# A change to a kernel

A Trainium2 kernel in Tile. Each change is traced through the code before it is run; then its result is given, and at the end why.

## The inputs

From the reference program:

~~~python
kernel_name = 'mk_conv_attn_hybrid_d2_conv_nchw256_68f6f3'
~~~

The reference program's inputs, by name, type and shape:

~~~text
x: float32 [2, 256, 64, 64]
L0_conv_W_in: float32 [256, 512]
L0_conv_conv_w: float32 [256, 4]
L0_conv_conv_b: float32 [256]
L0_conv_W_x: float32 [256, 48]
L0_conv_W_dt: float32 [16, 256]
L0_conv_b_dt: float32 [256]
L0_conv_A_log: float32 [256, 16]
L0_conv_D: float32 [256]
L0_conv_W_out: float32 [256, 256]
L1_attn_ln_gamma: float32 [256]
L1_attn_ln_beta: float32 [256]
L1_attn_f_in_proj_w: float32 [1024, 256]
L1_attn_f_conv_w: float32 [512, 1, 4]
L1_attn_f_conv_b: float32 [512]
L1_attn_f_x_proj_w: float32 [48, 512]
L1_attn_f_dt_proj_w: float32 [512, 16]
L1_attn_f_dt_proj_b: float32 [512]
L1_attn_f_A_log: float32 [512, 16]
L1_attn_f_D: float32 [512]
L1_attn_f_out_proj_w: float32 [256, 512]
L1_attn_b_in_proj_w: float32 [1024, 256]
L1_attn_b_conv_w: float32 [512, 1, 4]
L1_attn_b_conv_b: float32 [512]
L1_attn_b_x_proj_w: float32 [48, 512]
L1_attn_b_dt_proj_w: float32 [512, 16]
L1_attn_b_dt_proj_b: float32 [512]
L1_attn_b_A_log: float32 [512, 16]
L1_attn_b_D: float32 [512]
L1_attn_b_out_proj_w: float32 [256, 512]
L1_ffn_Wr: float32 [256, 8]
L1_ffn_br: float32 [8]
L1_ffn_W1: float32 [8, 256, 256]
L1_ffn_b1: float32 [8, 256]
L1_ffn_g1: float32 [8, 256]
L1_ffn_be1: float32 [8, 256]
L1_ffn_m1: float32 [8, 256]
L1_ffn_v1: float32 [8, 256]
L1_ffn_W2: float32 [8, 256, 256]
L1_ffn_b2: float32 [8, 256]
L1_ffn_g2: float32 [8, 256]
L1_ffn_be2: float32 [8, 256]
L1_ffn_m2: float32 [8, 256]
L1_ffn_v2: float32 [8, 256]
L1_ffn_Wo: float32 [8, 256, 256]
L1_ffn_bo: float32 [8, 256]
~~~

## The kernel

This version passes the check below. Parts that the changes do not touch are left out, as marked.

~~~python
from contextlib import ExitStack
import concourse.bass as bass
import concourse.tile as tile
from concourse import mybir
from concourse.masks import make_identity
from concourse._compat import with_exitstack
F32 = mybir.dt.float32
AF = mybir.ActivationFunctionType
ALU = mybir.AluOpType
AX = mybir.AxisListType
P = 128
NB, C, L = 2, 256, 4096
KC = C // P
T = 512
# ... lines 15 to 40 stand in the diff
    mean_w = const.tile([P, P], F32, name="mean_w")
    nc.vector.memset(mean_w, 1.0 / C)
    one_col = const.tile([P, 1], F32, name="one_col")
    nc.vector.memset(one_col, 1.0)
    eps5 = const.tile([P, 1], F32, name="eps5")
# ... lines 46 to 54 stand in the diff
    def centred(pool, psp, x, tag):
        n = x.shape[2]
        ps = psp.tile([P, T], F32, tag="ps", name=f"mean_{tag}")
        for k in range(KC):
            nc.tensor.matmul(ps[:, :n], mean_w, x[:, k, :], start=(k == 0), stop=(k == KC - 1))
        cen = pool.tile([P, KC, T], F32, tag="cen", name=f"cen_{tag}")
        nc.vector.tensor_tensor(
            cen, x, ps.rearrange("p (o t) -> p o t", o=1).to_broadcast([P, KC, T]), ALU.subtract
        )
        sq = pool.tile([P, KC, T], F32, tag="sq", name=f"sq_{tag}")
        nc.scalar.activation(sq, cen, AF.Square)
        var = psp.tile([P, T], F32, tag="ps", name=f"var_{tag}")
        for k in range(KC):
            nc.tensor.matmul(var, mean_w, sq[:, k, :], start=(k == 0), stop=(k == KC - 1))
        return cen, sq, var
    def over_channels(t):
        return t.rearrange("p (o t) -> p o t", o=1).to_broadcast([P, KC, T])
# ... lines 72 to 86 stand in the diff
        nc.vector.tensor_scalar(
            blk8, g16.rearrange("p (g o) -> p g o", o=1).to_broadcast([P, P // 8, 8]),
# ... lines 89 to 178 stand in the diff
                rhs = ck["nx"][:, k, ::-1] if job.flip else ck["nx"][:, k, :]
                nc.tensor.matmul(
                    ps, job.w["in"][:, k, m * P : (m + 1) * P], rhs,
# ... lines 182 to 340 stand in the diff
        ps_o = st.enter_context(tc.tile_pool(name="ps_o", bufs=1, space=PSUM))
        psp = st.enter_context(tc.tile_pool(name="psm", bufs=4, space=PSUM))
        wr = mw.tile([P, KC, E], F32, name="wr")
        nc.sync.dma_start(wr, a["Wr"].rearrange("(k p) e -> p k e", p=P))
        br = mw.tile([1, E], F32, name="br")
        nc.sync.dma_start(br, a["br"])
        bn = mw.tile([P, 2, 5, E, KC], F32, name="bn")
        nc.sync.dma_start(bn, a["bn"])
        bo = mw.tile([E, C], F32, name="bo")
        nc.sync.dma_start(bo, a["bo"])
        we = {}
        for e in range(E):
            for name in ("W1", "W2", "Wo"):
                we[name, e] = mw.tile([P, KC, C], F32, name=f"{name}_{e}")
                nc.sync.dma_start(we[name, e], a[name][e].rearrange("(k p) n -> p k n", p=P))
        nc.vector.tensor_scalar(wr, wr, 1.0 / NB, None, ALU.mult)
# ... lines 357 to 359 left out
        nc.vector.tensor_copy(
            sel, ident[:E, :E].rearrange("p (e o) -> p e o", o=1).to_broadcast([E, E, P])
# ... lines 362 to 365 left out
        of = mw.tile([P, 2, E, KC], F32, name="of")
        rsqrt(sc, bn[:, :, M_V], eps3)
        nc.vector.tensor_tensor(sc, sc, bn[:, :, M_G], ALU.mult)
        nc.vector.tensor_tensor(of, bn[:, :, M_B], bn[:, :, M_M], ALU.subtract)
        nc.vector.tensor_tensor(of, of, sc, ALU.mult)
        nc.vector.tensor_tensor(of, of, bn[:, :, M_BE], ALU.add)
        def tokens(i):
# ... lines 373 to 383 stand in the diff
                n = mk.tile([P, KC, T], F32, tag="n", name=f"n_{i}{b}", bufs=4)
                nc.vector.tensor_tensor(n, cen, over_channels(r), ALU.mult)
                xs.append(x)
                ns.append(n)
            return xs, ns
        def route(i, ns):
            q = T // P
            ps = psp.tile([P, q, E], F32, tag="ps", name=f"lg_{i}")
            for t in range(q):
                nc.tensor.matmul(ps[:, t, :], ones_row, br, start=True, stop=False)
                for b in range(NB):
                    for k in range(KC):
                        nc.tensor.matmul(
                            ps[:, t, :], ns[b][:, k, t * P : (t + 1) * P], wr[:, k, :],
                            start=False, stop=(b == NB - 1 and k == KC - 1),
                        )
            mx = mk.tile([P, q], F32, tag="mx", name=f"mx_{i}")
            nc.vector.tensor_reduce(mx, ps, AX.X, ALU.max)
            w = mk.tile([P, q, E], F32, tag="w", name=f"w_{i}")
            wide = [P, q, E]
            nc.vector.tensor_tensor(
                w, ps, mx.rearrange("p (q o) -> p q o", o=1).to_broadcast(wide), ALU.subtract
            )
            nc.scalar.activation(w, w, AF.Exp)
            sm = mk.tile([P, q], F32, tag="sm", name=f"sm_{i}")
            nc.vector.tensor_reduce(sm, w, AX.X, ALU.add)
            nc.vector.reciprocal(sm, sm)
            nc.vector.tensor_tensor(
                w, w, sm.rearrange("p (q o) -> p q o", o=1).to_broadcast(wide), ALU.mult
            )
            pt = psp.tile([P, T], F32, tag="ps", name=f"wt_{i}")
            for t in range(q):
                nc.tensor.transpose(pt[:E, t * P : (t + 1) * P], w[:, t, :], ident)
# ... lines 417 to 419 left out
        def layer(x, w, l, e, tag):
            h = mk.tile([P, KC, T], F32, tag=f"h{l}", name=f"h{l}_{tag}")
            for m in range(KC):
                ps = psp.tile([P, T], F32, tag="ps", name=f"hp{l}_{tag}_{m}")
# ... lines 424 to 428 left out
                nc.scalar.activation(
                    h[:, m, :], ps, AF.Relu,
                    bias=of[:, l, e, m : m + 1], scale=sc[:, l, e, m : m + 1],
                )
            return h
        def prepare(i):
            xs, ns = tokens(i)
            return xs, ns, route(i, ns)
        ready = prepare(0)
        for i in range(NCH):
            xs, ns, wt = ready
# ... lines 440 to 445 left out
            for e in range(E):
                wps = psp.tile([P, T], F32, tag="ps", name=f"wb_{i}_{e}")
                nc.tensor.matmul(wps, sel[:, e, :], wt, start=True, stop=True)
                wb = mk.tile([P, T], F32, tag="wb", name=f"wbs_{i}_{e}")
                nc.vector.tensor_copy(wb, wps)
                h1 = [layer(ns[b], we["W1", e], 0, e, f"{i}_{e}_{b}") for b in range(NB)]
                h2 = [layer(h1[b], we["W2", e], 1, e, f"{i}_{e}_{b}") for b in range(NB)]
                for b in range(NB):
                    nc.vector.tensor_tensor(h2[b], h2[b], over_channels(wb), ALU.mult)
# ... lines 455 to 460 left out
                if e == E // 2 and i + 1 < NCH:
                    ready = prepare(i + 1)
            for b in range(NB):
                o = mk.tile([P, KC, T], F32, tag="o", name=f"o_{i}{b}")
                nc.vector.tensor_tensor(o, y[:, b], xs[b], ALU.add)
# ... lines 466 to 468 left out
def kernel(**inputs):
    import numpy as np
    import concourse.bacc as bacc
    from concourse.bass_utils import run_bass_kernel_spmd
    g = {k: np.asarray(v) for k, v in inputs.items()}
    def parts(v):
        v = v.reshape(-1, P, *v.shape[1:])
        return np.ascontiguousarray(np.swapaxes(v, 0, 1))
# ... lines 477 to 492 stand in the diff
        [parts(g["L1_attn_ln_gamma"]), parts(g["L1_attn_ln_beta"])], axis=1
    )
    ffn = {k[7:]: v for k, v in g.items() if k.startswith("L1_ffn_")}
    for k in ("Wr", "W1", "W2", "Wo", "bo"):
        arrays[k] = ffn[k]
    arrays["br"] = ffn["br"].reshape(1, E)
    bn = np.stack([np.stack([ffn[f"{n}{l}"] for n in ("b", "g", "be", "m", "v")]) for l in (1, 2)])
    arrays["bn"] = bn.reshape(2, 5, E, KC, P).transpose(4, 0, 1, 2, 3)
    arrays = {f"in_{k}": np.ascontiguousarray(v) for k, v in arrays.items()}
    nc = bacc.Bacc("TRN2", target_bir_lowering=False, num_devices=1)
    aps = {
        k[3:]: nc.dram_tensor(k, v.shape, mybir.dt.from_np(v.dtype), kind="ExternalInput").ap()
        for k, v in arrays.items()
    }
    out = nc.dram_tensor("out_0", (NB, C, L), F32, kind="ExternalOutput").ap()
    with tile.TileContext(nc) as tc:
        hybrid_kernel(tc, aps, out)
    r = run_bass_kernel_spmd(nc, [arrays], core_ids=[0])
    return r.results[0]["out_0"].reshape(g["x"].shape)
~~~

## The check

Each version is built for the chip and then run in the instruction-level simulator with its race detector on. The run must end, and the outputs must be finite and agree with the reference within bounds. A version can fail by a data race, a semaphore race, a deadlock, NaN or inf, wrong values, a read of memory that it has not written, or a refusal by the build. The simulator fills memory that was never written with NaN and refuses most reads of bytes that still belong to an earlier tile. Tile gives a tile its slot at its first write; tiles of one tag take their slots in the order in which the code first writes them, while other ready work may be reordered; a deadlock over slots is found when the kernel is built.

## Change 1, to the kernel above

~~~diff
--- before.py
+++ after.py
@@ -15,26 +15,37 @@
 NCH = L // T
 NS = 16
 DTR = 16
-XW = DTR + 2 * NS
+QN = NS // 2
 E = 8
 V_CW, V_CB, V_DB, V_D, V_A = 0, 4, 5, 6, 7
 NV = V_A + NS
 M_B, M_G, M_BE, M_M, M_V = range(5)
 class Scan:
-    def __init__(self, params, din, batch, layer, flip):
+    def __init__(self, params, w, din, batch, layer, flip):
         self.params, self.din, self.nj = params, din, din // P
         self.batch, self.layer, self.flip = batch, layer, flip
-        self.w = {}
+        self.w = w
     def cols(self, c):
         c = NCH - 1 - c if self.flip else c
         return slice(c * T, (c + 1) * T)
+class Slots:
+    def __init__(self):
+        self.at = {}
+    def put(self, slot, queue, fn):
+        self.at.setdefault((slot, queue), []).append(fn)
+    def run(self, slot, queue):
+        for fn in self.at.pop((slot, queue), []):
+            fn()
+    def drain(self, upto):
+        for slot in range(upto):
+            for queue in ("sp", "pe", "act", "dve", "pool"):
+                self.run(slot, queue)
 @with_exitstack
 def hybrid_kernel(ctx: ExitStack, tc: tile.TileContext, a: dict, out: bass.AP):
     nc = tc.nc
     PSUM = bass.MemoryType.PSUM
     DRAM = bass.MemoryType.DRAM
     const = ctx.enter_context(tc.tile_pool(name="const", bufs=1))
-    resid = ctx.enter_context(tc.tile_pool(name="resid", bufs=1))
     drp = ctx.enter_context(tc.tile_pool(name="drp", bufs=1, space=DRAM))
     ident = const.tile([P, P], F32, name="ident")
     make_identity(nc, ident)
@@ -46,9 +57,8 @@
     nc.vector.memset(eps5, 1e-5)
     eps10 = const.tile([P, 1], F32, name="eps10")
     nc.vector.memset(eps10, 1e-10)
-    xres = resid.tile([P, KC, L], F32, name="xres")
-    t_dram = drp.tile([P, KC, L], F32, name="t_dram")
-    n2_dram = drp.tile([P, NCH, KC, T], F32, name="n2_dram")
+    t_dram = [drp.tile([P, KC, L], F32, name=f"t_dram{b}") for b in range(NB)]
+    n2_dram = [drp.tile([P, NCH, KC, T], F32, name=f"n2_dram{b}") for b in range(NB)]
     def rsqrt(dst, src, eps, scale=1.0):
         nc.scalar.activation(dst, src, AF.Ln, bias=eps, scale=scale)
         nc.scalar.activation(dst, dst, AF.Exp, scale=-0.5)
@@ -72,15 +82,18 @@
     with ExitStack() as st:
         wp = st.enter_context(tc.tile_pool(name="wp", bufs=1))
         wk = st.enter_context(tc.tile_pool(name="wk", bufs=1))
-        wk2 = st.enter_context(tc.tile_pool(name="wk2", bufs=2))
-        lnp = st.enter_context(tc.tile_pool(name="lnp", bufs=1))
-        bcp = st.enter_context(tc.tile_pool(name="bcp", bufs=3))
+        bcp = st.enter_context(tc.tile_pool(name="bcp", bufs=4))
         bcd = st.enter_context(tc.tile_pool(name="bcd", bufs=2, space=DRAM))
-        hp = st.enter_context(tc.tile_pool(name="hp", bufs=3))
+        bqp = st.enter_context(tc.tile_pool(name="bqp", bufs=6))
         ps_y = st.enter_context(tc.tile_pool(name="ps_y", bufs=1, space=PSUM))
-        psp = st.enter_context(tc.tile_pool(name="psp", bufs=4, space=PSUM))
+        ps_d = st.enter_context(tc.tile_pool(name="ps_d", bufs=2, space=PSUM))
+        psp = st.enter_context(tc.tile_pool(name="psp", bufs=2, space=PSUM))
         lngb = const.tile([P, 2, KC], F32, name="lngb")
         nc.sync.dma_start(lngb, a["ln_gb"])
+        one_row = const.tile([P, 1], F32, name="one_row")
+        nc.sync.dma_start(one_row, a["one_row"])
+        half = const.tile([P, P], F32, name="half")
+        nc.vector.tensor_scalar(half, ident, 0.5, None, ALU.mult)
         blk8 = const.tile([P, P // 8, 8], F32, name="blk8")
         g16 = const.tile([P, P // 8], F32, name="g16")
         nc.vector.tensor_reduce(g16, ident.rearrange("p (g k) -> p g k", k=8), AX.X, ALU.add)
@@ -89,90 +102,141 @@
             1.0 / 8, None, ALU.mult,
         )
         blk8 = blk8.rearrange("p g k -> p (g k)")
-        def load_weights(job, tag):
+        def load_weights(job, tag, sl):
             nj, w = job.nj, job.w
-            w["in"] = wp.tile([P, KC, 2 * job.din], F32, tag="w_in", name=f"w_in_{tag}")
-            nc.sync.dma_start(w["in"], job.params["W_in"].rearrange("(k p) n -> p k n", p=P))
-            vec = wp.tile([P, nj, NV], F32, tag="vec", name=f"vec_{tag}", bufs=2)
-            nc.sync.dma_start(vec, job.params["vec"])
-            w["x"] = wp.tile([P, nj, XW], F32, tag="w_x", name=f"w_x_{tag}")
-            nc.sync.dma_start(w["x"], job.params["W_x"].rearrange("(j p) n -> p j n", p=P))
-            w["dt"] = wp.tile([DTR, job.din], F32, tag="w_dt", name=f"w_dt_{tag}")
-            nc.sync.dma_start(w["dt"], job.params["W_dt"])
-            w["out"] = wp.tile([P, nj, C], F32, tag="w_out", name=f"w_out_{tag}", bufs=2)
-            nc.sync.dma_start(w["out"], job.params["W_out"].rearrange("(j p) n -> p j n", p=P))
-            w["conv"] = wp.tile([P, nj, 4, P], F32, tag="w_conv", name=f"w_conv_{tag}")
-            w["d"] = wp.tile([P, nj, P], F32, tag="w_d", name=f"w_d_{tag}", bufs=2)
+            def load():
+                vec = wp.tile([P, nj, NV], F32, tag="vec", name=f"vec_{tag}", bufs=2)
+                nc.sync.dma_start(vec, job.params["vec"])
+                w["vec"] = vec
+                w["in"] = wp.tile([P, KC, 2 * job.din], F32, tag="w_in", name=f"w_in_{tag}")
+                nc.sync.dma_start(w["in"], job.params["W_in"].rearrange("(k p) n -> p k n", p=P))
+                w["x"] = wp.tile([P, nj, P], F32, tag="w_x", name=f"w_x_{tag}")
+                nc.sync.dma_start(w["x"], job.params["W_x"].rearrange("(j p) n -> p j n", p=P))
+                w["dt"] = wp.tile([P, job.din], F32, tag="w_dt", name=f"w_dt_{tag}")
+                nc.sync.dma_start(w["dt"], job.params["W_dt"])
+                w["out"] = wp.tile([P, nj, C], F32, tag="w_out", name=f"w_out_{tag}", bufs=2)
+                nc.sync.dma_start(
+                    w["out"], job.params["W_out"].rearrange("(j p) n -> p j n", p=P)
+                )
+            def small():
+                w["cb"] = wp.tile([P, nj], F32, tag="w_cb", name=f"w_cb_{tag}", bufs=2)
+                nc.scalar.mul(w["cb"], w["vec"][:, :, V_CB], 0.5)
+                w["a"] = wp.tile([P, nj, NS], F32, tag="w_a", name=f"w_a_{tag}", bufs=2)
+                nc.scalar.activation(w["a"], w["vec"][:, :, V_A:], AF.Exp)
+                nc.scalar.mul(w["a"], w["a"], -1.0)
+                w["conv"] = wp.tile([P, nj, 4, P], F32, tag="w_conv", name=f"w_conv_{tag}")
+                w["d"] = wp.tile([P, nj, P], F32, tag="w_d", name=f"w_d_{tag}", bufs=2)
+            def diagonals(j):
+                for k in range(4):
+                    nc.scalar.mul(w["conv"][:, j, k, :], half, w["vec"][:, j, V_CW + k : V_CW + k + 1])
+                nc.scalar.mul(w["d"][:, j, :], ident, w["vec"][:, j, V_D : V_D + 1])
+            sl.put(0, "sp", load)
+            sl.put(1, "act", small)
             for j in range(nj):
-                for k in range(4):
-                    nc.gpsimd.tensor_scalar(
-                        w["conv"][:, j, k, :], ident,
-                        vec[:, j, V_CW + k : V_CW + k + 1], 0.5, ALU.mult, ALU.mult,
-                    )
-                nc.gpsimd.tensor_scalar(
-                    w["d"][:, j, :], ident, vec[:, j, V_D : V_D + 1], 1.0, ALU.mult, ALU.mult
-                )
-            w["cb"] = wp.tile([P, nj], F32, tag="w_cb", name=f"w_cb_{tag}", bufs=2)
-            nc.vector.tensor_scalar(w["cb"], vec[:, :, V_CB], 0.5, None, ALU.mult)
-            w["a"] = wp.tile([P, nj, NS], F32, tag="w_a", name=f"w_a_{tag}", bufs=2)
-            nc.scalar.activation(w["a"], vec[:, :, V_A:], AF.Exp)
-            nc.vector.tensor_scalar(w["a"], w["a"], -1.0, None, ALU.mult)
-            w["vec"] = vec
-            job.h = wp.tile([P, NS, nj], F32, tag="h_state", name=f"h_state_{tag}", bufs=2)
-            job.xs = wk.tile([P, nj, T + 3], F32, tag="xs", name=f"xs_{tag}")
+                sl.put(1 + j, "act", lambda j=j: diagonals(j))
+        def start_job(job, tag):
+            job.h = wp.tile([P, NS, job.nj], F32, tag="h_state", name=f"h_state_{tag}", bufs=2)
+            job.xs = wk.tile([P, job.nj, T + 3], F32, tag="xs", name=f"xs_{tag}")
             nc.vector.memset(job.xs[:, :, 0:3], 0.0)
-        def group_norm(job, tag):
-            src = a["x"][job.batch].rearrange("(k p) l -> p k l", p=P)
-            st6 = lnp.tile([P, KC, NCH, nc.vector.BN_STATS_DIM], F32, tag="st6", name=f"st6_{tag}")
-            for c in range(NCH):
-                s = slice(c * T, (c + 1) * T)
-                nc.sync.dma_start(xres[:, :, s], src[:, :, s])
-                for k in range(KC):
-                    nc.vector.bn_stats(st6[:, k, c, :], xres[:, k, s])
-            mv = lnp.tile([P, KC, 2], F32, tag="mv", name=f"mv_{tag}")
+        def stats_of(b):
+            st6 = wp.tile([P, KC, NCH, nc.vector.BN_STATS_DIM], F32, tag="st6", name=f"st6_{b}")
+            return st6
+        def group_norm(st6, jobs_of, tag):
+            mv = wk.tile([P, KC, 2], F32, tag="mv", name=f"mv_{tag}")
             for k in range(KC):
                 nc.vector.bn_aggr(mv[:, k, :], st6[:, k, :, :].rearrange("p c s -> p (c s)"))
             mean, var = mv[:, :, 0], mv[:, :, 1]
             ps = psp.tile([P, T], F32, tag="ps", name=f"gm_{tag}")
             nc.tensor.matmul(ps[:, :KC], blk8, mean, start=True, stop=True)
-            dm = lnp.tile([P, KC], F32, tag="dm", name=f"dm_{tag}")
+            dm = wk.tile([P, KC], F32, tag="dm", name=f"dm_{tag}")
             nc.vector.tensor_tensor(dm, mean, ps[:, :KC], ALU.subtract)
             nc.vector.tensor_tensor(dm, dm, dm, ALU.mult)
             nc.vector.tensor_tensor(dm, dm, var, ALU.add)
             ps2 = psp.tile([P, T], F32, tag="ps", name=f"gv_{tag}")
             nc.tensor.matmul(ps2[:, :KC], blk8, dm, start=True, stop=True)
-            job.gs = wp.tile([P, KC], F32, tag="gn_s", name=f"gn_s_{tag}")
-            rsqrt(job.gs, ps2[:, :KC], eps5)
-            job.gb = wp.tile([P, KC], F32, tag="gn_b", name=f"gn_b_{tag}")
-            nc.vector.scalar_tensor_tensor(job.gb, ps[:, :KC], -1.0, job.gs, ALU.mult, ALU.mult)
-        def normed(job, c, tag):
+            gs = wp.tile([P, KC], F32, tag="gn_s", name=f"gn_s_{tag}", bufs=2)
+            rsqrt(gs, ps2[:, :KC], eps5)
+            gb = wp.tile([P, KC], F32, tag="gn_b", name=f"gn_b_{tag}", bufs=2)
+            nc.vector.scalar_tensor_tensor(gb, ps[:, :KC], -1.0, gs, ALU.mult, ALU.mult)
+            jobs_of.gs, jobs_of.gb = gs, gb
+        l0 = dict(W_in=a["l0_W_in"], W_x=a["l0_W_x"], W_dt=a["l0_W_dt"], W_out=a["l0_W_out"], vec=a["l0_vec"])
+        lf, lb = (
+            {k: a[f"{d}_{k}"] for k in ("W_in", "W_x", "W_dt", "W_out", "vec")} for d in "fb"
+        )
+        kinds = [(l0, {}, 256, 0, False), (lf, {}, 512, 1, False), (lb, {}, 512, 1, True)]
+        jobs = [Scan(p, w, d, b, layer, flip) for p, w, d, layer, flip in kinds for b in range(NB)]
+        steps = [(job, c) for job in jobs for c in range(NCH)]
+        cks = [{} for _ in steps]
+        tags = [f"{n}_{c}" for n in range(len(jobs)) for c in range(NCH)]
+        def norm(i, s0, sl):
+            (job, c), ck, tag = steps[i], cks[i], tags[i]
             s = job.cols(c)
-            nx = wk2.tile([P, KC, T], F32, tag="nx", name=f"nx_{tag}", bufs=3)
+            b = job.batch
+            def alloc():
+                ck["nx"] = wk.tile([P, KC, T], F32, tag="nx", name=f"nx_{tag}", bufs=2)
+            if job.flip:
+                def load():
+                    alloc()
+                    nc.sync.dma_start(ck["nx"], n2_dram[b][:, NCH - 1 - c, :, :])
+                sl.put(s0, "sp", load)
+                return
+            def load_x():
+                alloc()
+                ck["x"] = wk.tile([P, KC, T], F32, tag="x", name=f"x_{tag}")
+                src = t_dram[b] if job.layer else a["x"][b].rearrange("(k p) l -> p k l", p=P)
+                nc.sync.dma_start(ck["x"], src[:, :, s])
+            sl.put(max(s0 - 4, 0), "sp", load_x)
             if job.layer == 0:
+                def scale():
+                    for k in range(KC):
+                        nc.scalar.activation(
+                            ck["nx"][:, k, :], ck["x"][:, k, :], AF.Identity,
+                            bias=job.gb[:, k : k + 1], scale=job.gs[:, k : k + 1],
+                        )
+                sl.put(s0, "act", scale)
+                return
+            def mean():
+                ck["ps"] = psp.tile([P, T], F32, tag="ps", name=f"mean_{tag}")
                 for k in range(KC):
-                    nc.vector.tensor_scalar(
-                        nx[:, k, :], xres[:, k, s],
-                        job.gs[:, k : k + 1], job.gb[:, k : k + 1], ALU.mult, ALU.add,
-                    )
-            elif job.flip:
-                nc.sync.dma_start(nx, n2_dram[:, NCH - 1 - c, :, :])
-            else:
-                x = xres[:, :, s]
-                cen, n1, var = centred(lnp, psp, x, tag)
-                r1 = lnp.tile([P, T], F32, tag="r1", name=f"r1_{tag}")
-                rsqrt(r1, var, eps5)
-                r2 = lnp.tile([P, T], F32, tag="r2", name=f"r2_{tag}")
-                rsqrt(r2, var, eps10, scale=1.0 + 1e-5)
-                nc.vector.tensor_tensor(n1, cen, over_channels(r1), ALU.mult)
-                nc.gpsimd.tensor_tensor(x, x, n1, ALU.add)
-                nc.vector.tensor_tensor(cen, cen, over_channels(r2), ALU.mult)
+                    nc.tensor.matmul(
+                        ck["ps"], mean_w, ck["x"][:, k, :], start=(k == 0), stop=(k == KC - 1)
+                    )
+            def centre():
+                ck["cen"] = wk.tile([P, KC, T], F32, tag="cen", name=f"cen_{tag}")
+                nc.vector.tensor_tensor(ck["cen"], ck["x"], over_channels(ck["ps"]), ALU.subtract)
+            def square():
+                ck["n1"] = wk.tile([P, KC, T], F32, tag="n1", name=f"n1_{tag}")
+                nc.scalar.activation(ck["n1"], ck["cen"], AF.Square)
+            def variance():
+                ck["var"] = psp.tile([P, T], F32, tag="ps", name=f"var_{tag}")
+                for k in range(KC):
+                    nc.tensor.matmul(
+                        ck["var"], mean_w, ck["n1"][:, k, :], start=(k == 0), stop=(k == KC - 1)
+                    )
+            def roots():
+                ck["r1"] = psp.tile([P, T], F32, tag="ps", name=f"r1_{tag}")
+                rsqrt(ck["r1"], ck["var"], eps5)
+                rsqrt(ck["var"], ck["var"], eps10, scale=1.0 + 1e-5)
+            def divide():
+                nc.vector.tensor_tensor(ck["n1"], ck["cen"], over_channels(ck["r1"]), ALU.mult)
+                nc.vector.tensor_tensor(ck["cen"], ck["cen"], over_channels(ck["var"]), ALU.mult)
+            def add():
+                nc.gpsimd.tensor_tensor(ck["x"], ck["x"], ck["n1"], ALU.add)
+            def affine():
                 for k in range(KC):
                     nc.scalar.activation(
-                        nx[:, k, :], cen[:, k, :], AF.Identity,
+                        ck["nx"][:, k, :], ck["cen"][:, k, :], AF.Identity,
                         bias=lngb[:, 1, k : k + 1], scale=lngb[:, 0, k : k + 1],
                     )
-                nc.sync.dma_start(n2_dram[:, c, :, :], nx)
-            return nx
+            def store():
+                nc.sync.dma_start(n2_dram[b][:, c, :, :], ck["nx"])
+                nc.sync.dma_start(t_dram[b][:, :, s], ck["x"])
+            for d, queue, fn in (
+                (0, "pe", mean), (1, "dve", centre), (1, "act", square), (2, "pe", variance),
+                (3, "act", roots), (4, "dve", divide), (4, "pool", add), (5, "act", affine),
+                (6, "sp", store),
+            ):
+                sl.put(s0 + d, queue, fn)
         def in_proj(job, ck, m, name):
             ps = psp.tile([P, T], F32, tag="ps", name=name)
             for k in range(KC):
@@ -182,159 +246,351 @@
                     start=(k == 0), stop=(k == KC - 1),
                 )
             return ps
-        def gate(job, ck, tag):
-            ck["sz"] = wk.tile([P, job.nj, T], F32, tag="sz", name=f"sz_{tag}")
-            for j in range(job.nj):
-                ps = in_proj(job, ck, job.nj + j, f"z_{tag}_{j}")
-                th = wk2.tile([P, T], F32, tag="th", name=f"thz_{tag}_{j}")
-                nc.scalar.activation(th, ps, AF.Tanh, scale=0.5)
-                nc.vector.scalar_tensor_tensor(
-                    ck["sz"][:, j, :], th, 1.0, ps, ALU.add, ALU.mult
+        def pair_tile(ck, key, j, tag, bufs):
+            if j % 2 == 0:
+                ck[key, j // 2] = wk.tile([P, 2, T], F32, tag=key, name=f"{key}_{tag}_{j}", bufs=bufs)
+            return ck[key, j // 2][:, j % 2, :]
+        def prepare(i, s0, sl, rate=1):
+            (job, c), ck, tag = steps[i], cks[i], tags[i]
+            nj, w = job.nj, job.w
+            def xs(j):
+                ps = {}
+                def pe():
+                    ps[0] = in_proj(job, ck, j, f"xs_{tag}_{j}")
+                def act():
+                    if j == 0 and c:
+                        nc.scalar.copy(job.xs[:, :, 0:3], job.xs[:, :, T : T + 3])
+                    nc.scalar.copy(job.xs[:, j, 3:], ps[0])
+                return pe, act, None
+            def conv(j):
+                v = {}
+                def pe():
+                    v["ps"] = psp.tile([P, T], F32, tag="ps", name=f"conv_{tag}_{j}")
+                    for k in range(4):
+                        nc.tensor.matmul(
+                            v["ps"], w["conv"][:, j, k, :], job.xs[:, j, k : k + T],
+                            start=(k == 0), stop=(k == 3),
+                        )
+                def act():
+                    if j == 0:
+                        nc.scalar.preload_act_table_set("exp_and_others")
+                    v["th"] = wk.tile([P, T], F32, tag="th", name=f"thx_{tag}_{j}", bufs=3)
+                    nc.scalar.activation(v["th"], v["ps"], AF.Tanh, bias=w["cb"][:, j : j + 1])
+                    nc.scalar.activation(v["th"], v["th"], AF.Identity, bias=one_col)
+                def dve():
+                    xc = pair_tile(ck, "xc", j, tag, 3)
+                    nc.vector.scalar_tensor_tensor(
+                        xc, v["ps"], w["cb"][:, j : j + 1], v["th"], ALU.add, ALU.mult
+                    )
+                return pe, act, dve
+            def x_proj():
+                v = {}
+                def pe():
+                    v["ps"] = psp.tile([P, T], F32, tag="ps", name=f"dbc_{tag}")
+                    for j in range(nj):
+                        nc.tensor.matmul(
+                            v["ps"], w["x"][:, j, :], ck["xc", j // 2][:, j % 2, :],
+                            start=(j == 0), stop=(j == nj - 1),
+                        )
+                def act():
+                    ck["dbc"] = wk.tile([P, T], F32, tag="dbc", name=f"dbc_{tag}")
+                    nc.scalar.activation(ck["dbc"], v["ps"], AF.Identity, bias=one_row)
+                    ck["bc"] = bcd.tile([2, NS, T], F32, tag="bc", name=f"bcd_{tag}")
+                    nc.sync.dma_start(
+                        ck["bc"].rearrange("h s t -> (h s) t"), ck["dbc"][DTR + 1 : DTR + 1 + 2 * NS, :]
+                    )
+                return pe, act, None
+            def softplus(j):
+                v = {}
+                def pe():
+                    v["ps"] = psp.tile([P, T], F32, tag="ps", name=f"dt_{tag}_{j}")
+                    nc.tensor.matmul(
+                        v["ps"], w["dt"][:, j * P : (j + 1) * P], ck["dbc"], start=True, stop=True
+                    )
+                def act():
+                    if j == 0:
+                        nc.scalar.preload_act_table_set("natural_log_exp_and_others")
+                    v["th"] = wk.tile([P, T], F32, tag="th", name=f"sp_{tag}_{j}", bufs=3)
+                    nc.scalar.activation(v["th"], v["ps"], AF.Abs)
+                    nc.scalar.activation(v["th"], v["th"], AF.Exp, scale=-1.0)
+                    nc.scalar.activation(v["th"], v["th"], AF.Ln, bias=one_col)
+                def dve():
+                    dt = pair_tile(ck, "dt", j, tag, 3)
+                    nc.vector.scalar_tensor_tensor(dt, v["ps"], 0.0, v["th"], ALU.max, ALU.add)
+                    if j % 2:
+                        ck["dt_done", j // 2] = True
+                return pe, act, dve
+            def gate(j):
+                v = {}
+                def pe():
+                    v["ps"] = in_proj(job, ck, nj + j, f"z_{tag}_{j}")
+                def act():
+                    if j == 0:
+                        nc.scalar.preload_act_table_set("exp_and_others")
+                    v["th"] = wk.tile([P, T], F32, tag="th", name=f"thz_{tag}_{j}", bufs=3)
+                    nc.scalar.activation(v["th"], v["ps"], AF.Tanh, scale=0.5)
+                def dve():
+                    sz = pair_tile(ck, "sz", j, tag, 4)
+                    nc.vector.scalar_tensor_tensor(sz, v["th"], 1.0, v["ps"], ALU.add, ALU.mult)
+                return pe, act, dve
+            def put(s, fns):
+                for d, queue, fn in zip(range(3), ("pe", "act", "dve"), fns):
+                    if fn is not None:
+                        sl.put(s + d, queue, fn)
+            if c == 0:
+                if "in" not in w:
+                    load_weights(job, tag, sl)
+                    s0 = max(s0, 4)
+                sl.put(s0, "act", lambda: start_job(job, tag))
+            if nj == 2:
+                order = [xs(0), xs(1), conv(0), conv(1)]
+            else:
+                order = [xs(0), xs(1), conv(0), xs(2), conv(1), xs(3), conv(2), conv(3)]
+            for n, fns in enumerate(order):
+                put(s0 + n // rate, fns)
+            s0 += len(order) // rate
+            put(s0 + 2, x_proj())
+            s0 += 4
+            for j in range(nj):
+                put(s0 + j // rate, softplus(j))
+            s0 += nj // rate
+            if i + 1 < len(steps):
+                norm(i + 1, s0, sl)
+                s0 += 5 if steps[i + 1][0].layer and not steps[i + 1][0].flip else 1
+            for j in range(nj):
+                put(s0 + j, gate(j))
+            return s0 + nj + 2
+        quads = [
+            (i, jp, n) for i, (job, _) in enumerate(steps) for jp in range(job.nj // 2) for n in range(QN)
+        ]
+        nq = len(quads)
+        bq, bt, ct, da, y = {}, {}, {}, {}, {}
+        loads, wanted = [], []
+        def load_bc(g, h, store):
+            i, _, n = quads[g]
+            t = bcp.tile([P, 2, T], F32, tag=f"bc{h}", name=f"bc{h}_{g}")
+            nc.sync.dma_start(t, cks[i]["bc"][h, 2 * n : 2 * n + 2, :].partition_broadcast(P))
+            store[g] = t
+        def want(h, *gs):
+            loads.extend((h, g) for g in gs if g < nq)
+        def flush():
+            while loads and "bc" in cks[quads[loads[0][1]][0]]:
+                h, g = loads.pop(0)
+                load_bc(g, h, ct if h else bt)
+        def want_b(*gs):
+            wanted.extend(g for g in gs if g < nq)
+            while wanted and wanted[0] in bt and ("dt_done", quads[wanted[0]][1]) in cks[quads[wanted[0]][0]]:
+                emit_b(wanted.pop(0))
+        def emit_b(g):
+            i, jp, n = quads[g]
+            ck = cks[i]
+            if n == 0:
+                ck["xdt", jp] = wk.tile([P, 2, T], F32, tag="xdt", name=f"xdt_{g}", bufs=2)
+                nc.gpsimd.tensor_tensor(ck["xdt", jp], ck["dt", jp], ck["xc", jp], ALU.mult)
+            bq[g] = bqp.tile([P, 2, 2, T], F32, tag="bq", name=f"bq_{g}")
+            nc.gpsimd.tensor_tensor(
+                bq[g],
+                ck["xdt", jp].rearrange("p (o j) t -> p o j t", o=1).to_broadcast([P, 2, 2, T]),
+                bt.pop(g).rearrange("p s (o t) -> p s o t", o=1).to_broadcast([P, 2, 2, T]),
+                ALU.mult,
+            )
+        def emit_decay(g, s):
+            if g >= nq or ("dt_done", quads[g][1]) not in cks[quads[g][0]]:
+                return
+            i, jp, n = quads[g]
+            da[g, s] = ps_d.tile([P, 2, T], F32, tag="da", name=f"da_{g}_{s}")
+            for j in range(2):
+                nc.scalar.activation(
+                    da[g, s][:, j, :], cks[i]["dt", jp][:, j, :], AF.Exp,
+                    scale=steps[i][0].w["a"][:, 2 * jp + j, 2 * n + s : 2 * n + s + 1],
                 )
-                yield
-        def proj(job, c, ck, tag):
-            nj, w = job.nj, job.w
-            if c == 0:
-                load_weights(job, tag)
-                if job.layer == 0:
-                    group_norm(job, tag)
-                yield
-            w = job.w
-            ck["nx"] = normed(job, c, tag)
-            yield
-            if c:
-                nc.gpsimd.tensor_copy(job.xs[:, :, 0:3], job.xs[:, :, T : T + 3])
-            for j in range(nj):
-                ps = in_proj(job, ck, j, f"xs_{tag}_{j}")
-                nc.scalar.copy(job.xs[:, j, 3:], ps)
-                yield
-            ck["xc"] = wk.tile([P, nj, T], F32, tag="xc", name=f"xc_{tag}")
-            xc = ck["xc"]
-            for j in range(nj):
-                ps = psp.tile([P, T], F32, tag="ps", name=f"conv_{tag}_{j}")
-                for k in range(4):
+        def emit_scan(g, s):
+            i, jp, n = quads[g]
+            job, c = steps[i]
+            d = da[g, s]
+            for j in range(2):
+                b = bq[g][:, s, j, :]
+                nc.vector.tensor_tensor_scan(
+                    d[:, j, :] if n % 2 else b, d[:, j, :], b,
+                    job.h[:, 2 * n + s, 2 * jp + j : 2 * jp + j + 1] if c else 0.0,
+                    ALU.mult, ALU.add,
+                )
+        def emit_times_c(g, s):
+            i, jp, n = quads[g]
+            job, _ = steps[i]
+            d = da.pop((g, s))
+            nc.vector.tensor_tensor(
+                bq[g][:, s, :, :], d, ct[g][:, s : s + 1, :].to_broadcast([P, 2, T]), ALU.mult
+            )
+            nc.vector.tensor_copy(job.h[:, 2 * n + s, 2 * jp : 2 * jp + 2], d[:, :, T - 1])
+        def emit_carry(g):
+            i, jp, n = quads[g]
+            job, _ = steps[i]
+            nc.scalar.copy(
+                job.h[:, 2 * n : 2 * n + 2, 2 * jp : 2 * jp + 2], bq[g][:, :, :, T - 1]
+            )
+        def emit_times_c_quad(g):
+            nc.gpsimd.tensor_tensor(
+                bq[g], bq[g],
+                ct[g].rearrange("p s (o t) -> p s o t", o=1).to_broadcast([P, 2, 2, T]), ALU.mult,
+            )
+        def emit_sum(g, ss):
+            i, jp, n = quads[g]
+            for s in ss:
+                for j in range(2):
                     nc.tensor.matmul(
-                        ps, w["conv"][:, j, k, :], job.xs[:, j, k : k + T],
-                        start=(k == 0), stop=(k == 3),
-                    )
-                th = wk2.tile([P, T], F32, tag="th", name=f"thx_{tag}_{j}")
-                nc.scalar.activation(th, ps, AF.Tanh, bias=w["cb"][:, j : j + 1])
-                nc.scalar.activation(xc[:, j, :], ps, AF.Identity, bias=w["cb"][:, j : j + 1])
-                nc.vector.scalar_tensor_tensor(
-                    xc[:, j, :], th, 1.0, xc[:, j, :], ALU.add, ALU.mult
+                        y[i, jp][:, j, :], ident, bq[g][:, s, j, :], start=False,
+                        stop=(n == QN - 2 and s == 1),
+                    )
+        def emit_skip(i, jp):
+            job, _ = steps[i]
+            y[i, jp] = ps_y.tile([P, 2, T], F32, tag="y", name=f"y_{i}_{jp}")
+            for j in range(2):
+                nc.tensor.matmul(
+                    y[i, jp][:, j, :], job.w["d"][:, 2 * jp + j, :], cks[i]["xc", jp][:, j, :],
+                    start=True, stop=False,
                 )
-                yield
-            ps = psp.tile([P, T], F32, tag="ps", name=f"dbc_{tag}")
-            for j in range(nj):
-                nc.tensor.matmul(
-                    ps[:XW, :], w["x"][:, j, :], xc[:, j, :], start=(j == 0), stop=(j == nj - 1)
-                )
-            dbc = wk2.tile([XW, T], F32, tag="dbc", name=f"dbcs_{tag}")
-            nc.scalar.copy(dbc, ps[:XW, :])
-            ck["bc"] = bcd.tile([2, NS, T], F32, tag="bc", name=f"bc_{tag}")
-            nc.sync.dma_start(ck["bc"].rearrange("h s t -> (h s) t"), dbc[DTR:, :])
-            yield
-            ck["dt"] = wk2.tile([P, nj, T], F32, tag="dt", name=f"dt_{tag}")
-            ck["xdt"] = wk2.tile([P, nj, T], F32, tag="xdt", name=f"xdt_{tag}")
-            for j in range(nj):
-                ps = psp.tile([P, T], F32, tag="ps", name=f"dt_{tag}_{j}")
-                nc.tensor.matmul(
-                    ps, w["dt"][:, j * P : (j + 1) * P], dbc[:DTR, :], start=True, stop=True
-                )
-                ex = wk2.tile([P, T], F32, tag="th", name=f"ex_{tag}_{j}")
-                db = w["vec"][:, j, V_DB : V_DB + 1]
-                nc.vector.tensor_scalar(ex, ps, db, 40.0, ALU.add, ALU.min)
-                nc.scalar.activation(ex, ex, AF.Exp)
-                nc.scalar.activation(ex, ex, AF.Ln, bias=one_col)
-                nc.vector.scalar_tensor_tensor(ck["dt"][:, j, :], ps, db, ex, ALU.add, ALU.max)
-                nc.gpsimd.tensor_tensor(
-                    ck["xdt"][:, j, :], ck["dt"][:, j, :], xc[:, j, :], ALU.mult
-                )
-                yield
-        def state(job, c, s, ck, tag):
-            nj = job.nj
-            bc = bcp.tile([P, 2, T], F32, tag="bc", name=f"bc_{tag}_{s}")
-            nc.sync.dma_start(bc, ck["bc"][:, s, :].partition_broadcast(P))
-            da = wk2.tile([P, nj, T], F32, tag="da", name=f"da_{tag}_{s}")
-            h = hp.tile([P, nj, T], F32, tag="h", name=f"h_{tag}_{s}")
-            for j in range(nj):
-                nc.scalar.activation(
-                    da[:, j, :], ck["dt"][:, j, :], AF.Exp, scale=job.w["a"][:, j, s : s + 1]
-                )
-            nc.gpsimd.tensor_tensor(h, ck["xdt"], bc[:, 0:1, :].to_broadcast([P, nj, T]), ALU.mult)
-            for j in range(nj):
-                nc.vector.tensor_tensor_scan(
-                    h[:, j, :], da[:, j, :], h[:, j, :],
-                    job.h[:, s, j : j + 1] if c else 0.0, ALU.mult, ALU.add,
-                )
-            nc.vector.tensor_copy(job.h[:, s, :], h[:, :, T - 1])
-            return h, bc
-        def sum_states(job, s, ck, h, bc):
-            nj = job.nj
-            eng = nc.gpsimd if s % 4 == 3 else nc.vector
-            eng.tensor_tensor(h, h, bc[:, 1:2, :].to_broadcast([P, nj, T]), ALU.mult)
-            for j in range(nj):
-                nc.tensor.matmul(ck["y"][:, j, :], ident, h[:, j, :], start=False, stop=(s == NS - 1))
-        def start_sum(job, ck, tag):
-            ck["y"] = ps_y.tile([P, job.nj, T], F32, tag="y", name=f"y_{tag}")
-            for j in range(job.nj):
-                nc.tensor.matmul(
-                    ck["y"][:, j, :], job.w["d"][:, j, :], ck["xc"][:, j, :], start=True, stop=False
-                )
-        def finish(job, c, ck, tag):
-            sz, nj = ck["sz"], job.nj
-            nc.vector.scalar_tensor_tensor(sz, ck["y"], 0.5, sz, ALU.mult, ALU.mult)
-            s = job.cols(c)
+        def emit_gate(i, jp):
+            sz = cks[i]["sz", jp]
+            nc.vector.scalar_tensor_tensor(sz, y.pop((i, jp)), 0.5, sz, ALU.mult, ALU.mult)
+        def finish(i, s0, sl):
+            (job, c), ck, tag = steps[i], cks[i], tags[i]
+            s, b = job.cols(c), job.batch
+            v = {}
+            def load():
+                v["x"] = wk.tile([P, KC, T], F32, tag="xr", name=f"xr_{tag}")
+                src = t_dram[b] if job.layer else a["x"][b].rearrange("(k p) l -> p k l", p=P)
+                nc.sync.dma_start(v["x"], src[:, :, s])
+            def project(m):
+                v[m] = psp.tile([P, T], F32, tag="ps", name=f"o_{tag}_{m}")
+                for j in range(job.nj):
+                    nc.tensor.matmul(
+                        v[m], job.w["out"][:, j, m * P : (m + 1) * P], ck["sz", j // 2][:, j % 2, :],
+                        start=(j == 0), stop=(j == job.nj - 1),
+                    )
+            def add(m):
+                x = v["x"][:, m, :]
+                x = x[:, ::-1] if job.flip else x
+                nc.vector.tensor_tensor(x, v[m], x, ALU.add)
+            sl.put(max(s0 - 3, 0), "sp", load)
             for m in range(KC):
-                ps = psp.tile([P, T], F32, tag="ps", name=f"o_{tag}_{m}")
-                for j in range(nj):
-                    nc.tensor.matmul(
-                        ps, job.w["out"][:, j, m * P : (m + 1) * P], sz[:, j, :],
-                        start=(j == 0), stop=(j == nj - 1),
-                    )
-                x = xres[:, m, s]
-                x = x[:, ::-1] if job.flip else x
-                nc.vector.tensor_tensor(x, ps, x, ALU.add)
-            if job.flip and job.batch < NB - 1:
-                nc.sync.dma_start(t_dram[:, :, s], xres[:, :, s])
-        l0 = dict(W_in=a["l0_W_in"], W_x=a["l0_W_x"], W_dt=a["l0_W_dt"], W_out=a["l0_W_out"], vec=a["l0_vec"])
-        lf, lb = (
-            {k: a[f"{d}_{k}"] for k in ("W_in", "W_x", "W_dt", "W_out", "vec")} for d in "fb"
-        )
-        for b in range(NB):
-            jobs = [Scan(l0, 256, b, 0, False), Scan(lf, 512, b, 1, False), Scan(lb, 512, b, 1, True)]
-            steps = [(n, job, c) for n, job in enumerate(jobs) for c in range(NCH)]
-            cks = [{} for _ in steps]
-            tags = [f"{b}{n}{c}" for n, _, c in steps]
-            for _ in proj(steps[0][1], 0, cks[0], tags[0]):
-                pass
-            last = None
-            done = None
-            for i, (n, job, c) in enumerate(steps):
-                ck, tag = cks[i], tags[i]
-                def ahead():
-                    yield from gate(job, ck, tag)
-                    if i + 1 < len(steps):
-                        yield from proj(steps[i + 1][1], steps[i + 1][2], cks[i + 1], tags[i + 1])
-                work = ahead()
-                for s in range(NS):
-                    h, bc = state(job, c, s, ck, tag)
-                    if s == 1:
-                        if done is not None:
-                            finish(*done)
-                            done = None
-                        start_sum(job, ck, tag)
-                    if last is not None:
-                        sum_states(*last)
-                    last = (job, s, ck, h, bc)
-                    if s >= 1:
-                        for _ in range(2):
-                            next(work, None)
-                for _ in work:
-                    pass
-                done = (job, c, ck, tag)
-            sum_states(*last)
-            finish(*done)
+                sl.put(s0 + m, "pe", lambda m=m: project(m))
+                sl.put(s0 + m + 2, "dve", lambda m=m: add(m))
+            sl.put(s0 + KC + 2, "sp", lambda: nc.sync.dma_start(t_dram[b][:, :, s], v["x"]))
+        st6 = stats_of(0)
+        for q in range(4):
+            t = bqp.tile([P, KC, 2, T], F32, tag="bq", name=f"gx_{q}")
+            nc.sync.dma_start(
+                t, a["x"][0].rearrange("(k p) (q l) -> p q k l", p=P, q=4)[:, q].rearrange("p k (h t) -> p k h t", h=2)
+            )
+            for k in range(KC):
+                for h in range(2):
+                    nc.vector.bn_stats(st6[:, k, 2 * q + h, :], t[:, k, h, :])
+        group_norm(st6, jobs[0], "0")
+        sl = Slots()
+        norm(0, 4, sl)
+        sl.drain(20)
+        sl = Slots()
+        end = prepare(0, 0, sl)
+        sl.drain(end + 8)
+        want(0, 0, 1, 2)
+        want(1, 0, 1)
+        want(0, 3, 4)
+        flush()
+        want_b(0, 1, 2)
+        emit_decay(0, 0)
+        last = None
+        st6 = None
+        for i, (job, c) in enumerate(steps):
+            sl = Slots()
+            np_ = job.nj // 2
+            wide = job.nj == 4
+            if i:
+                finish(i - 1, 3 if wide else 5, sl)
+            if i + 1 < len(steps):
+                prepare(i + 1, 5 if wide else 0, sl, 1 if wide or steps[i + 1][0].nj == 2 else 2)
+            if i < 4:
+                def chunk_stats(k, c=c):
+                    v = {}
+                    def load():
+                        v["x"] = wk.tile([P, KC, T], F32, tag="cen", name=f"xst_{c}_{k}")
+                        nc.sync.dma_start(
+                            v["x"],
+                            a["x"][1].rearrange("(k p) l -> p k l", p=P)[:, :, (2 * c + k) * T : (2 * c + k + 1) * T],
+                        )
+                    def stat():
+                        for kk in range(KC):
+                            nc.vector.bn_stats(st6[:, kk, 2 * c + k, :], v["x"][:, kk, :])
+                    return load, stat
+                if i == 0:
+                    st6 = stats_of(1)
+                for k in range(2):
+                    load, stat = chunk_stats(k)
+                    sl.put(4 + 6 * k, "sp", load)
+                    sl.put(7 + 6 * k, "dve", stat)
+            if i == 5:
+                sl.put(10, "dve", lambda: group_norm(st6, jobs[1], "1"))
+            g0 = quads.index((i, 0, 0))
+            for q in range(np_ * QN):
+                g = g0 + q
+                _, jp, n = quads[g]
+                for s in range(2):
+                    slot = 2 * q + s
+                    first = slot % (2 * QN)
+                    sl.run(slot, "sp")
+                    flush()
+                    if first == 2 and last is not None:
+                        emit_gate(*last)
+                        last = None
+                    sl.run(slot, "dve")
+                    if first == 3:
+                        emit_skip(i, jp)
+                    sl.run(slot, "pe")
+                    if s == 0:
+                        if n % 2 == 0:
+                            if g >= 1:
+                                emit_sum(g - 1, (1,))
+                            if g >= 2:
+                                emit_sum(g - 2, (0, 1))
+                                bq.pop(g - 2)
+                                bq.pop(g - 1)
+                                ct.pop(g - 2)
+                                ct.pop(g - 1)
+                    elif n % 2:
+                        emit_sum(g, (0,))
+                    if first == 0 and g:
+                        pi, pjp, _ = quads[g - 1]
+                        last = (pi, pjp)
+                    if s == 0 and n % 2:
+                        emit_carry(g - 1)
+                    if s == 0:
+                        emit_decay(g, 1)
+                    else:
+                        emit_decay(g + 1, 0)
+                    sl.run(slot, "act")
+                    if s == 0 and n % 2:
+                        emit_times_c_quad(g - 1)
+                        want_b(g + 2, g + 3)
+                        want(1, g + 1, g + 2)
+                        want(0, g + 4, g + 5)
+                        flush()
+                    sl.run(slot, "pool")
+                    emit_scan(g, s)
+                    if n % 2:
+                        emit_times_c(g, s)
+            if sl.at:
+                sl.drain(64)
+                flush()
+                want_b()
+                emit_decay(g + 1, 0)
+        g = nq - 1
+        emit_sum(g, (1,))
+        emit_sum(g - 1, (0, 1))
+        i = len(steps) - 1
+        emit_gate(i, steps[i][0].nj // 2 - 1)
+        sl = Slots()
+        finish(i, 0, sl)
+        sl.drain(10)
     with ExitStack() as st:
         mw = st.enter_context(tc.tile_pool(name="mw", bufs=1))
         mk = st.enter_context(tc.tile_pool(name="mk", bufs=2))
@@ -373,11 +629,8 @@
             s = slice(i * T, (i + 1) * T)
             xs, ns = [], []
             for b in range(NB):
-                if b < NB - 1:
-                    x = mk.tile([P, KC, T], F32, tag="x", name=f"x_{i}")
-                    nc.sync.dma_start(x, t_dram[:, :, s])
-                else:
-                    x = xres[:, :, s]
+                x = mk.tile([P, KC, T], F32, tag="x", name=f"x_{i}{b}", bufs=4)
+                nc.sync.dma_start(x, t_dram[b][:, :, s])
                 cen, _, var = centred(mk, psp, x, f"m{i}{b}")
                 r = mk.tile([P, T], F32, tag="r", name=f"r_{i}{b}")
                 rsqrt(r, var, eps5)
@@ -477,16 +730,30 @@
     def vec(conv_w, conv_b, dt_b, D, A_log):
         cols = [conv_w.reshape(-1, 4), conv_b[:, None], dt_b[:, None], D[:, None], A_log]
         return parts(np.concatenate(cols, axis=1))
+    def x_cols(w):
+        o = np.zeros((w.shape[0], P), w.dtype)
+        o[:, :DTR] = w[:, :DTR]
+        o[:, DTR + 1 : DTR + 1 + 2 * NS] = w[:, DTR:]
+        return o
+    def dt_rows(w, b):
+        o = np.zeros((P, w.shape[1]), w.dtype)
+        o[:DTR] = w
+        o[DTR] = b
+        return o
     arrays = {"x": g["x"].reshape(NB, C, L)}
+    arrays["one_row"] = np.zeros((P, 1), np.float32)
+    arrays["one_row"][DTR] = 1.0
     l0 = {k[8:]: v for k, v in g.items() if k.startswith("L0_conv_")}
-    for k in ("W_in", "W_x", "W_dt", "W_out"):
+    for k in ("W_in", "W_out"):
         arrays[f"l0_{k}"] = l0[k]
+    arrays["l0_W_x"] = x_cols(l0["W_x"])
+    arrays["l0_W_dt"] = dt_rows(l0["W_dt"], l0["b_dt"])
     arrays["l0_vec"] = vec(l0["conv_w"], l0["conv_b"], l0["b_dt"], l0["D"], l0["A_log"])
     for d in "fb":
         l1 = {k[10:]: v for k, v in g.items() if k.startswith(f"L1_attn_{d}_")}
         arrays[f"{d}_W_in"] = l1["in_proj_w"].T
-        arrays[f"{d}_W_x"] = l1["x_proj_w"].T
-        arrays[f"{d}_W_dt"] = l1["dt_proj_w"].T
+        arrays[f"{d}_W_x"] = x_cols(l1["x_proj_w"].T)
+        arrays[f"{d}_W_dt"] = dt_rows(l1["dt_proj_w"].T, l1["dt_proj_b"])
         arrays[f"{d}_W_out"] = l1["out_proj_w"].T
         arrays[f"{d}_vec"] = vec(l1["conv_w"], l1["conv_b"], l1["dt_proj_b"], l1["D"], l1["A_log"])
     arrays["ln_gb"] = np.stack(
~~~

### Trace

1. The diff, hunk by hunk.
 - Constants and classes: `XW` goes and `QN = 8` comes; `Scan` takes a shared `w`; `Slots` holds callbacks by slot and queue.
 - Setup: `xres` goes; `t_dram` and `n2_dram` become per-batch lists.
 - Pools: `bqp` (6), `bcp` (4), `ps_y` (1), `ps_d` (2), `psp` (2); new `one_row` and `half`.
 - Weights, group norm and `norm` become callbacks. In-place PSUM roots; tags `x`, `cen`, `n1`, `nx`.
 - `prepare` (xs, conv, x_proj, softplus, gate), the quad scan, `finish`, and the main loop over 48 steps.
 - Token phase: every `x` comes from `t_dram[b]`, bufs=4.
 - Host: `x_cols`, `dt_rows`, `one_row`.

2. PSUM: `y` is [P,2,512] F32, 4096 bytes, 2 banks. `da` takes 2 x 2 = 4 banks and `ps` 2 x 1 = 2. The sum is 8 banks, which the Trainium skill's PSUM page gives per partition. It fits.

3. SBUF in bytes per partition.
 - `bq` 6 x 8192 = 49152; `bc0` and `bc1` 2 x 4 x 4096 = 32768.
 - `wp`: w_in 8192, vec 736, w_x 2048, w_dt 2048, w_out 8192, w_conv 8192, w_d 4096, h_state 512, w_a 512, the rest about 580; about 35100.
 - `wk`: xs about 8256, nx 8192, x, cen, n1 and xr 16384, xc 12288, th 6144, dbc 2048, dt 12288, sz 16384, xdt 8192, small 64; about 90240.
 - Constants: about 2300.
 - The total is about 209560 against about 208 KiB, the trn2 usable figure of the Trainium skill's SBUF page. It fits with about 3.3 KB left.

4. Operand legality. The gpsimd multiplies and the add use `xdt`, `dt`, `xc`, `bt`, `bq`, `ct`, `x`, `n1`, all SBUF. The scan reads `d` (PSUM) and `b` (SBUF). `divide` reads `cen` and one PSUM tensor. `conv` dve reads `ps` and `th`. No VectorE instruction takes two PSUM tensors.

5. Host layout. `x_cols` leaves column 16 zero, so PSUM row 16 is 0 and `bias=one_row` makes it 1; `dt_rows` puts the bias in row 16. Rows 17 to 48 of `dbc` (B and C) meet zero rows of `W_dt`. The DMA takes `dbc[17:49]`, 32 rows, matching `bc`. Consistent.

6. y accumulation, one trip of a pair. `emit_gate` at first==2 reads the old `y`; `emit_skip` at first==3 starts the new one; the first `emit_sum(g,(0,))` comes later in that same slot. The last sum is `emit_sum(g - 2, (0, 1))` with n = 6, which matches `stop=(n == QN - 2 and s == 1)`. Each j has its own bank, so one start does not clear the other's bits.

7. Buffers of the quads. At g=1, bq 0 to 4 are live; at g=2 the sums release 0 and 1; at g=3, 5 and 6 come. Six slots suffice. ct holds at most four. `loads` is one FIFO: at i=15, `(0,8)` heads it until `bc` of step 16 exists (act, slot 11), so `(1,6)` and `(1,7)` are issued at slot 12, before their use at slots 14 and 15. No cycle.

8. Could `psp` with 2 buffers deadlock? In narrow steps o_0 and o_1 are opened at slots 5 and 6, and `dbc` also at 6. `dbc` waits for o_0, whose reader is `add(0)` at slot 7 on DVE; that reader needs only `v["x"]` and o_0. No dependency returns to `dbc`. No cycle in this place.

9. Now the emission order in `prepare`. `put` places pe at s, act at s+1, dve at s+2. In the main loop a slot runs sp, dve, pe, act, pool. So a pe callback in slot s is emitted before an act callback in slot s. Does every `conv(j)` pe come after the `xs(j)` act that writes `job.xs[:, j, 3:]`?
 - nj=2, rate 1: xs(0) index 0, act 1; conv(0) index 2. xs(1) act 2; conv(1) index 3. Good.
 - nj=4, rate 1, s0=5: xs(0) act 6, conv(0) 7; xs(1) act 7, conv(1) 9; xs(2) act 9, conv(2) 11; xs(3) act 11, conv(3) 12. Good.

10. Rate 2: `1 if wide or steps[i + 1][0].nj == 2 else 2`. At i=15 the job has nj=2, so `wide` is False, and step 16 has nj=4; rate is 2. This is c == 0 with a new weight dict, so `s0 = max(0, 4)` = 4. With `put(s0 + n // rate, fns)`:
 - slot 4: xs(0), xs(1); slot 5: conv(0), xs(2); slot 6: conv(1), xs(3); slot 7: conv(2), conv(3).
 - xs(0) act lands in slot 5; conv(0) pe also in slot 5. Slot 5 is below 16, so it runs in the main loop, where `sl.run(slot, "pe")` precedes `sl.run(slot, "act")`.

11. So conv(0)'s matmul reads `job.xs[:, 0, k : k + T]` before `nc.scalar.copy(job.xs[:, j, 3:], ps[0])` is issued. Who has written those bytes? `start_job` runs in act of slot 4 and makes a new `xs_16` tile, with `nc.vector.memset(job.xs[:, :, 0:3], 0.0)`. Only columns 0 to 2 are written; columns 3 to 514 of j=0 are not. Could Tile move the copy first? In traced order the read precedes the write, so the dependency is write-after-read: the copy waits for the matmul. Reordering cannot mend it.

12. Same test for the others at rate 2: xs(1) act 5, conv(1) 6, good; xs(2) act 6, conv(2) 7, good; xs(3) act 7, conv(3) pe 7, the same fault. At the transition to step 32, `wide` is True, so rate is 1 and the order holds.

13. What do the bytes hold? Tag `xs` has one slot, used before by the layer-0 tiles [P,2,515]. Columns 3 to 514 of j=0 still belong to that earlier tile, and j=3 lies past what those tiles covered. Either way the new tile never wrote them. The first such read is conv(0) of step 16.

14. The remaining places are briefer. Double `emit_decay(g + 1, 0)` after the drains at i=14 and 15 writes an unread `da` tile; it is wasteful, not wrong. In the token phase `x` has four slots and lfb1's rows reach `t_dram[1]` before it; in order.

15. Weighing: space, banks, operand rules and slot cycles close. The certain fault, on any schedule, is the conv(0) read at the step-15-to-16 transition, caused by rate 2 packing conv(0) into the slot of xs(0)'s copy. The forecast is a refused read of bytes that the new `xs` tile has not written, before any output is compared.

Verdict before the run: it reads memory that it has not written, or goes out of bounds (chance of passing: 4 in 100).

### Result

The version read memory that it had not written, or went out of bounds.

~~~text
RuntimeError: Attempt to read data for sbuf tensor xs_2_0_4522 (id: 664) accessed memory that's potentially conflicting with
  - xs_1_0_2229 (line 139, id: 340)
~~~

## Trying a fix

Steps 10 to 12 found this fault: the reader is `xs_2_0_4522` (id 664), the `xs` tile of step 16, whose slot last held `xs_1_0_2229` (line 139, id 340). At rate 2 each `conv(j)` needs its matmul at least two slots after `xs(j)`; reordering supplies that.

~~~diff
--- before.py
+++ after.py
@@ -346,5 +346,5 @@
                 order = [xs(0), xs(1), conv(0), conv(1)]
             else:
-                order = [xs(0), xs(1), conv(0), xs(2), conv(1), xs(3), conv(2), conv(3)]
+                order = [xs(0), xs(1), xs(2), xs(3), conv(0), conv(1), conv(2), conv(3)]
             for n, fns in enumerate(order):
                 put(s0 + n // rate, fns)
~~~

At rate 2 the copies are traced in slots 5 and 6, and the convolutions' matmuls in slots 6 and 7, each after its own copy. `x_proj` stays at slot 10, so the loads of `ct` keep their place; at rate 1 every gap is four slots. No space is added. The two `ps` buffers see a new order, but no reader waits on a later tile. A second fault in the wide layers could still be hidden. Chance of passing: 85 in 100.

The patched version passed the check.

The run confirms that the reordered list clears this read and the check passes; the patched version was not run on a chip. It is a cure: each convolution's matmul now reads what its own copy wrote, and so waits for that copy. `xs_2_0_4522` is the tile that is read; the reader is the matmul of `conv(0)`. The patch gives up the interleaving of `xs` and `conv` at rate 1 too, where the old order already held: `conv(0)` moves two slots later. "at rate 1 every gap is four slots" holds for `nj` 4 only; with `nj` 2 the gap is two. No further place to mend shows.

## Why change 1 failed

The rule is the traced order in the code: with pe at s and the copy in act at s+1, and pe run before act inside a slot, the reader's pe must stand at s+2 or later. Before the change the generator `proj` traced each `nc.scalar.copy(job.xs[:, j, 3:], ps)` before the convolution loop began, so no slot arithmetic was involved.

On a chip (not run) the copy stays behind the matmul as write-after-read, so `conv(0)` would take stale layer-0 values: wrong output.

The trace in hindsight. The forecast was right and so was its cause. Steps 10 and 11 decided it. The tile that step 11 calls `xs_16` is `xs_2_0`, since `tags` builds the name from job and chunk. The message bears out step 13 for `j` = 0: those bytes still belonged to a layer-0 tile, `xs_1_0`. The second place, `conv(3)` in slot 7, which step 12 found, is mended in the patched version as well, where the last copies come in act slot 6. The double `emit_decay` of step 14 remains there and does not fail the check; the pass also bears out the space and slot-cycle closings of steps 2, 3, 7 and 8, for the build and the simulator only.

To carry over. When callbacks are queued by slot and a rate packs several entries into one slot, recompute for each rate and each job transition whether the writer's slot and queue come before the reader's in the emission order.
